# A change to a kernel

A Trainium2 kernel in raw Bass. Each change is traced through the code before it is run; then its result is given, and at the end why.

## The inputs

From the reference program:

~~~python
kernel_name = 'mk_adaln_d1_jaxref_r8_d2fa8e'
~~~

The reference program's inputs, by name, type and shape:

~~~text
L0_attn_x: float32 [2, 512, 256]
L0_attn_w_qkv: float32 [256, 768]
L0_attn_w_o: float32 [256, 256]
L0_attn_dw1: float32 [256, 1, 4, 128]
L0_attn_qkw: float32 [1, 4, 128, 4, 16]
L0_attn_dd_w: float32 [256, 1, 64]
L0_ffn_router_w: float32 [256, 8]
L0_ffn_gate_w: float32 [8, 256, 256]
L0_ffn_up_w: float32 [8, 256, 256]
L0_ffn_down_w: float32 [8, 256, 256]
L0_ffn_shared_gate_w: float32 [256, 256]
L0_ffn_shared_up_w: float32 [256, 256]
L0_ffn_shared_down_w: float32 [256, 256]
L0_c: float32 [2, 256]
L0_wmod: float32 [256, 1536]
~~~

## The kernel

This version passes the check below. Parts that the changes do not touch are left out, as marked.

~~~python
import concourse.bass as bass
from concourse import mybir
from contextlib import ExitStack, contextmanager
P = 128
F32 = mybir.dt.float32
BF16 = mybir.dt.bfloat16
ALU = mybir.AluOpType
ACT = mybir.ActivationFunctionType
AX = mybir.AxisListType
MASKED = 1e30
class Done:
    def __init__(self, sem):
        self.sem, self.base, self.n = sem, 0, 0
    def mark(self, ins, by=1):
        ins.then_inc(self.sem, by)
        self.n += by
        return self.base + self.n
    def now(self):
        return self.base + self.n
    def enter(self, var, per):
        saved = (self.base, self.n)
        self.base, self.n = self.base + self.n + var * per, 0
# ... lines 23 to 25 left out
        self.base, self.n = saved[0], saved[1] + times * per
def adaln_layer(nc, x, w_qkv, w_oT, dw1, qkw, dd_w, router_w, gate_w, up_w, down_w,
                shared_gate, shared_up, shared_down, cT, wmod, slots_in, slots_out, out):
    BT, D = x.shape
    B = cT.shape[1]
    T = BT // B
    NT = BT // P
    TI = T // P
    KT = D // P
    C, _, M4 = qkw.shape
    N = M4 // 4
    HD = D // N
    R = 2
    G = N // 4
# ... lines 40 to 43 left out
    QSCALE = -float(HD) ** -0.5
    LN_EPS, RMS_EPS = 1e-5, 1e-6
    TRI = [P * (t * (t + 1) // 2) for t in range(TI + 1)]
    TRK = [P * (TI * s - s * (s - 1) // 2) for s in range(TI + 1)]
    assert D == 256 and N == 16 and C == 4 and TI == 4 and F == D and E == 8
    assert NSLOT * P >= BT + E * (P - 1) and NSLOT % 4 == 0
    with ExitStack() as ctx:
        def sb(name, shape, dt=F32):
            return ctx.enter_context(nc.sbuf_tensor(name, shape, dt))
        def sem(name):
            return ctx.enter_context(nc.semaphore(name))
        bank = [ctx.enter_context(nc.psum_tensor(f"bank{i}", [P, 512], F32)) for i in range(8)]
        xs = sb("xs", [P, NT, D])
# ... lines 57 to 63 stand in the diff
        mean_var = sb("mean_var", [P, NT, 2])
        nw = sb("nw", [P, 3, 64])
        rstd = sb("rstd", [P, NT])
        rrms = sb("rrms", [P, 64])
        early = sb("early", [P, KT * 3 * D + KT * C * P])
# ... lines 69 to 72 left out
        woT_s = sb("woT_s", [P, KT, D])
# ... lines 74 to 76 left out
        DD = sb("DD", [P, NT, 64])
# ... lines 78 to 87 left out
        QW = part(R * KT, T)
# ... lines 89 to 92 left out
        HQ = sb("HQ", [P, R, TRI[TI]])
        HK = sb("HK", [P, R, TRK[TI]])
        Hp = early[:, :].rearrange("p (r n) -> p r n", r=R)
        O = sb("O", [P, TI, D])
        VK = sb("VK", [P, TI, N, 2, HD])
        QCg = sb("QCg", [P, T])
        KCg = sb("KCg", [P, T])
        Wq2 = sb("Wq2", [P, TI, R, 4])
        Wk2 = sb("Wk2", [P, TI, R, 4])
        DG = sb("DG", [P, 2, TI, R, 2, P])
        late4 = sb("late4", [P, 4096])
        Hk = late4[:, 0:R * TRK[TI]].rearrange("p (r n) -> p r n", r=R)
        VW = DG[:, 0, :, :, :, :].rearrange("p s r j c -> p s r (j c)")
        X = sb("X", [P, 4, T])
        Xf = X[:, :, :].rearrange("p a n -> p (a n)")
        XH = [Xf[:, 0:TRI[TI]], late4[:, R * TRK[TI]:R * TRK[TI] + TRI[TI]]]
        Y = sb("Y", [P, 2, T])
        YT = [Y[:, 1, 2 * P:3 * P], Y[:, 1, 0:2 * P], Xf[:, TRI[TI]:TRI[TI] + 3 * P], Y[:, 0, :]]
        hT = sb("hT", [P, 2, KT, P])
        ZT = [Y[:, 1, 3 * P:4 * P], late4[:, R * TRK[TI] + TRI[TI]:], Xf[:, TRI[TI] + 3 * P:TRI[TI] + 6 * P],
              hT[:, :, :, :].rearrange("p a k t -> p (a k t)")]
        PT = sb("PT", [P, 2, T])
        rowmin = sb("rowmin", [P, 4])
        rowsum = sb("rowsum", [P, 4])
        rsum = sb("rsum", [P, 4])
# ... lines 118 to 124 stand in the diff
        gh = late[:, 1024:2048].rearrange("p (a c t) -> p a c t", a=2, c=C)
        wmod_s = [QC[:, :, :].rearrange("p a b -> p (a b)")[:, 0:6 * D],
                  KC[:, :, :].rearrange("p a b -> p (a b)")[:, 0:6 * D]]
        stackv = late4
        stack = [stackv[:, 512 * i:512 * i + 512] for i in range(5)]
# ... lines 130 to 137 left out
        slot_y = PT[:, :, :].rearrange("p a (b d) -> p (a b) d", d=D)
        slot_xT = O[:, 0:2, :].rearrange("p s (k t) -> p s k t", k=KT)
# ... lines 140 to 145 left out
        before = sb("before", [P, P])
# ... lines 147 to 155 left out
        d_x, d_c, d_wm, d_w, d_out = (sem(n) for n in ("d_x", "d_c", "d_wm", "d_w", "d_out"))
        d_zero, d_gu, d_shared, d_scatter = sem("d_zero"), sem("d_gu"), sem("d_shared"), sem("d_scatter")
        d_slot = [sem(f"d_slot{i}") for i in range(RING)]
        d_y = [sem(f"d_y{i}") for i in range(RING)]
        d_back = [sem(f"d_back{i}") for i in range(NT)]
        dve_done, pool_done = sem("dve_done"), sem("pool_done")
        dve_step, pe_step, pool_step = sem("dve_step"), sem("pe_step"), sem("pool_step")
        pool_ready, ones_ready = sem("pool_ready"), sem("ones_ready")
        c_exp, c_ready, mod_mm, mod_copied = (sem(n) for n in ("c_exp", "c_ready", "mod_mm", "mod_copied"))
        var_ready, root_ready = sem("var_ready"), sem("root_ready")
        h_ready, hT_mm, hT_ready = sem("h_ready"), sem("hT_mm"), sem("hT_ready")
        dwh_mm, g_sq, g_arg, g_tanh, g_ready = (sem(n) for n in ("dwh_mm", "g_sq", "g_arg", "g_tanh", "g_ready"))
        proj_mm, proj_copied = sem("proj_mm"), sem("proj_copied")
# ... lines 169 to 176 stand in the diff
        hp_mm, hp_ready, hv_mm = sem("hp_mm"), sem("hp_ready"), sem("hv_mm")
        o_ready, oT_mm, oT_ready, ao_mm, x1_ready = (sem(n) for n in ("o_ready", "oT_mm", "oT_ready", "ao_mm", "x1_ready"))
        h2_ready, h2_mm, h2_T, r_mm, r_max = (sem(n) for n in ("h2_ready", "h2_mm", "h2_T", "r_mm", "r_max"))
        half_ready, one_ready, rank_mm, rows_scaled, route_ready, slot_known = (
            sem(n) for n in ("half_ready", "one_ready", "rank_mm", "rows_scaled", "route_ready", "slot_known"))
        xT_mm, xT_ready, y_ready, zeros_ready = sem("xT_mm"), sem("xT_ready"), sem("y_ready"), sem("zeros_ready")
        gu_mm, th_ready, hm_ready, hmT_mm, hmT_ready, dn_mm, dn_read, out_ready = (
            sem(n) for n in ("gu_mm", "th_ready", "hm_ready", "hmT_mm", "hmT_ready", "dn_mm", "dn_read", "out_ready"))
        C_LOGIT, C_PT, C_HP, C_ONE, C_E, C_X1 = 16, 8, 8, 1, 2, 1
        STEPS = 4 * TI
        T_LAG = 6
# ... lines 188 to 190 left out
        def counted(done, loop, times, per):
            with loop as var:
                saved = done.enter(var, per)
                yield var
                done.leave(saved, times, per)
        def run_groups(fori, step, lag):
            for k in range(lag):
                step(0, k, False)
            with fori(0, G - 1) as g:
                for k in range(lag, STEPS + lag):
                    step(g, k, False)
            for k in range(lag, STEPS + lag):
                step(G - 1, k, True)
        def bc(ap, axis, n):
            a = ap.unsqueeze(axis)
            shape = list(a.shape)
            shape[axis] = n
            return a.broadcast_to(shape)
# ... lines 209 to 213 left out
        def expert_weights(base, e=None):
# ... lines 215 to 233 left out
        def _(sp):
# ... lines 235 to 243 left out
            sp.dma_start(woT_s[:, :, :], w_oT.rearrange("(k p) n -> p k n", p=P)).then_inc(d_w, 16)
            sp.dma_start(rw_s[:, :, :], router_w.rearrange("(k p) n -> p k n", p=P)).then_inc(d_w, 16)
            sp.wait_ge(zeros_ready, 1)
            sp.dma_start(slots_in.rearrange("(a p) d -> p a d", p=P), bc(zeros, 1, NSLOT)).then_inc(d_zero, 16)
# ... lines 248 to 256 left out
            sp.wait_ge(pair_ready, B * G * 2 * TI + C_ONE)
            load_expert(shared_s, shared_gate, shared_up, shared_down, d_shared)
            for r in range(RING):
                sp.sem_inc(d_y[r], 16)
            with sp.Fori(0, NSLOT // RING) as i:
                for r in range(RING):
                    sp.wait_ge(y_ready, i * RING + (r + 1))
                    sp.dma_start(slots_out[bass.ds(i * (RING * P) + r * P, P), :], slot_y[:, r, :]).then_inc(d_y[r], 16)
            for t in range(NT):
                sp.wait_ge(out_ready, t + 1)
                sp.dma_start(out[P * t:P * (t + 1), :], xs[:, t, :]).then_inc(d_out, 16)
            sp.wait_ge(d_out, 16 * NT)
        @block.gpsimd
# ... lines 270 to 276 stand in the diff
                pool.affine_select(out=m[:, :], in_=m[:, :], compare_op=ALU.not_equal, fill=1.0,
                                   base=0, pattern=[[-1, P]], channel_multiplier=1)
            pool.affine_select(out=mask_b[:, :], in_=mask_b[:, :], compare_op=ALU.is_ge, fill=MASKED,
                               base=0, pattern=[[-1, P]], channel_multiplier=1)
# ... lines 281 to 295 left out
            pool.sem_inc(pair_ready, C_ONE)
            pool.sem_inc(vw_ready, C_ONE)
            pool.wait_ge(d_zero, 16)
            with pool.Fori(0, B) as b:
                pool.wait_ge(stack_act, (b + 1) * 3 * TI)
                pool.wait_ge(stack_dve, (b + 1) * 2 * TI)
                def prepare(g, p, s, after=None):
# ... lines 303 to 305 left out
                    else:
                        pool.wait_ge(term_ready, after)
                    if s == 0:
                        pool.wait_ge(logit_read, (b * G + g) * STEPS + (8 * p + 8 - STEPS + C_LOGIT))
                    pool.sem_inc(pool_step, 1)
# ... lines 311 to 315 left out
                    if s == 0:
                        pool.sem_inc(pool_step, 1)
# ... lines 318 to 329 left out
                pool.wait_ge(x1_ready, b * TI + C_X1)
                pool.sem_inc(pool_step, 1)
                pool.memset(Hk[:, :, :], 0.0)
                pool.memset(Hp[:, :, :], 0.0).then_inc(sums_clear, 1)
                def step(g, k, last):
                    def term(k):
                        t, m = at(k)
                        y = YT[t][:, 0:P * (t + 1)]
                        pool.wait_ge(prod_ready, (b * G + g) * STEPS + (k + 1))
                        pool.sem_inc(pool_step, 1)
                        pool.tensor_tensor(y, y, ZT[t][:, 0:P * (t + 1)], ALU.add).then_inc(term_ready, 1)
# ... lines 341 to 352 left out
                pool.wait_ge(logit_read, (b + 1) * G * STEPS - 8 + C_LOGIT)
# ... lines 354 to 366 left out
            with pool.Fori(0, NSLOT // RING - 1) as i:
                for r in range(RING):
                    pool.wait_ge(xT_mm, i * RING + (r + 1))
                    pool.dma_start(slot_x[:, r, :], slots_in[bass.ds(i * (RING * P) + (RING + r) * P, P), :]).then_inc(d_slot[r], 16)
            for r in range(RING):
                pool.wait_ge(d_y[r], 16 * (NSLOT // RING + 1))
            for t in range(NT):
                pool.indirect_dma_start(out=back[:, t, :], out_offset=None, in_=slots_out[:, :],
                                        in_offset=bass.IndirectOffsetOnAxis(ap=row_of[:, t:t + 1], axis=0)).then_inc(d_back[t], 16)
        @block.scalar
        def _(act):
            act.sem_inc(pt_ready, C_E)
            act.sem_inc(hmT_ready, C_E)
            act.sem_inc(xT_ready, C_E)
            act.sem_inc(proj_copied, C_E)
            act.wait_ge(d_c, 16)
            act.activation(c_e[:, 0, :], c_s[:, :], ACT.Exp, scale=-1.0).then_inc(c_exp, 1)
            for i in range(3 * B):
                act.wait_ge(mod_mm, i + 1)
                act.activation(mod[:, i // 3, 512 * (i % 3):512 * (i % 3) + 512], bank[i][:, :], ACT.Copy).then_inc(mod_copied, 1)
# ... lines 387 to 390 left out
            with act.Fori(0, B) as b:
                for t in range(TI):
                    tile, p = b * TI + t, t % 2
                    bk = bank[4 * p:4 * p + 4]
                    act.wait_ge(hT_mm, tile + 1)
                    act.activation(hT[:, p, :, :], bk[0][:, 0:D].rearrange("p (k t) -> p k t", k=KT), ACT.Copy).then_inc(hT_ready, 1)
                    act.wait_ge(dwh_mm, tile + 1)
                    act.activation(gl[:, p, :], bk[2][:, :], ACT.Square).then_inc(g_sq, 1)
# ... lines 399 to 405 left out
                    act.activation(W[:, tile, :], bk[3][:, 0:D], ACT.Copy, scale=0.5).then_inc(proj_copied, 1)
            root(1, 64)
            with act.Fori(0, B) as b:
                for t in range(TI):
                    tile = b * TI + t
                    act.wait_ge(stack_mm, tile * 5 + 1)
                    act.activation(QC[:, :, P * t:P * (t + 1)], bank[0][:, :].rearrange("p (a t) -> p a t", t=P), ACT.Copy).then_inc(stack_act, 1)
                    act.wait_ge(stack_mm, tile * 5 + 3)
                    act.activation(KC[:, :, P * t:P * (t + 1)], bank[2][:, :].rearrange("p (a t) -> p a t", t=P), ACT.Copy).then_inc(stack_act, 1)
                    act.wait_ge(stack_mm, tile * 5 + 5)
                    act.activation(QT[:, :, P * t:P * (t + 1)], bank[4][:, 0:2 * P].rearrange("p (a t) -> p a t", t=P), ACT.Copy)
                    act.activation(KTr[:, :, P * t:P * (t + 1)], bank[4][:, 2 * P:4 * P].rearrange("p (a t) -> p a t", t=P), ACT.Copy).then_inc(stack_act, 1)
                for t in range(TI):
                    for r in range(R):
                        n = 4 * t + 2 * r
                        act.wait_ge(hh_mm, b * 16 + (n + 1))
                        act.activation(HQ[:, r, TRI[t]:TRI[t + 1]], bank[n % 8][:, 0:P * (t + 1)], ACT.Copy).then_inc(hq_copied, 1)
                act.wait_ge(hq_copied, (b + 1) * 8)
                def step(g, k, last):
                    base = (b * G + g) * STEPS
                    def product(k):
                        t, m = at(k)
                        if k % 8 == 0:
                            act.wait_ge(w2_ready, (b * G + g) * 2 + (k // 8 + 1))
                        act.wait_ge(logit_read, base + (k - 3 + C_LOGIT))
                        act.activation(YT[t][:, 0:P * (t + 1)], HQ[:, 0, TRI[t]:TRI[t + 1]], ACT.Copy, scale=Wq2[:, t, 0, m:m + 1])
                        act.activation(ZT[t][:, 0:P * (t + 1)], HQ[:, 1, TRI[t]:TRI[t + 1]], ACT.Copy,
                                       scale=Wq2[:, t, 1, m:m + 1]).then_inc(prod_ready, 1)
                    def exponential(k):
                        t, m = at(k)
                        x = XH[m % 2][:, TRI[t]:TRI[t + 1]]
                        act.wait_ge(logit_read, base + (k + 1 + C_LOGIT))
                        act.activation(x, x, ACT.Exp, bias=rowmin[:, t:t + 1], scale=-1.0,
                                       accum_out=rowsum[:, t:t + 1]).then_inc(exp_done, 1)
                    def diagonal(k):
                        t, m = at(k)
                        act.wait_ge(rsum_ready, base + (k + 1))
                        act.activation(RD[:, m % 2 * TI + t, :], ident[:, :], ACT.Copy, scale=rsum[:, t:t + 1]).then_inc(rd_ready, 1)
                    def transposed(k):
                        s, m = at(k)
# ... lines 446 to 452 stand in the diff
                    if k >= 1 and (k - 1 < STEPS or not last):
                        diagonal(k - 1)
                    if k + 2 < STEPS or not last:
                        product(k + 2)
                    if k < STEPS or not last:
                        exponential(k)
# ... lines 459 to 470 stand in the diff
                act.activation(x2T[:, :, P * t:P * (t + 1)], bank[t % 2][:, 0:D].rearrange("p (k t) -> p k t", k=KT), ACT.Copy).then_inc(h2_T, 1)
            act.wait_ge(r_max, 1)
            act.activation(rbest[:, :], rbest[:, :], ACT.Tanh, scale=0.5).then_inc(half_ready, 1)
            def step(i, j, last):
                def slot_transposed(j):
                    act.wait_ge(xT_mm, i * RING + (j + 1))
                    act.wait_ge(gu_mm, i * RING + (NT + j - 1))
                    act.activation(slot_xT[:, j % 2, :, :], bank[6 + j % 2][:, 0:D].rearrange("p (k t) -> p k t", k=KT), ACT.Copy).then_inc(xT_ready, 1)
                def tanh(j):
                    act.wait_ge(gu_mm, i * RING + (NT + j + 1))
                    act.wait_ge(hm_ready, i * RING + (NT + j - 1 + C_E))
                    act.activation(Y[:, j % 2, 0:F], bank[j % 2][:, 0:F], ACT.Tanh, scale=0.5).then_inc(th_ready, 1)
                def hidden_transposed(j):
                    act.wait_ge(hmT_mm, i * RING + (NT + j + 1 + C_E))
                    act.wait_ge(dn_mm, i * RING + (NT + j - 1 + C_E))
                    act.activation(hT[:, j % 2, :, :], bank[2 + j % 2][:, 0:F].rearrange("p (k t) -> p k t", k=KT), ACT.Copy).then_inc(hmT_ready, 1)
                if j >= 0 and there(j, last):
                    slot_transposed(j)
                if there(j - 2, last):
                    hidden_transposed(j - 2)
                if there(j - 1, last):
                    tanh(j - 1)
            run_experts(act.Fori, step)
        @block.vector
        def _(dve):
            done = Done(dve_done)
            def wait(v):
                dve.wait_ge(dve_done, v)
# ... lines 499 to 504 stand in the diff
            dve.memset(ones[:, :], 1.0).then_inc(ones_ready, 1)
            dve.wait_ge(ones_ready, 1)
            dve.wait_ge(c_exp, 1)
            wait(done.mark(dve.tensor_scalar(c_e[:, 1, :], c_e[:, 0, :], 1.0, None, ALU.add)))
            wait(done.mark(dve.reciprocal(c_e[:, 2, :], c_e[:, 1, :])))
            wait(done.mark(dve.tensor_tensor(c_e[:, 0, :], c_e[:, 2, :], c_s[:, :], ALU.mult)))
            for i in range(KT * B):
                ins = dve.tensor_scalar(c_rows[i], ones[:, :], c_e[:, 0, i:i + 1], None, ALU.mult)
            ins.then_inc(c_ready, 1)
            def layernorm_stats():
# ... lines 515 to 520 left out
                dve.tensor_scalar(nw[:, 0, 0:NT], mean_var[:, :, 1], LN_EPS, None, ALU.add).then_inc(var_ready, 1)
            def rsqrt(i, n, r):
                dve.wait_ge(root_ready, i + 1)
                wait(done.mark(dve.reciprocal(r, nw[:, 1, 0:n])))
                wait(done.mark(dve.tensor_tensor(nw[:, 2, 0:n], r, r, ALU.mult)))
                wait(done.mark(dve.tensor_tensor(nw[:, 2, 0:n], nw[:, 2, 0:n], nw[:, 0, 0:n], ALU.mult)))
                wait(done.mark(dve.tensor_scalar(nw[:, 2, 0:n], nw[:, 2, 0:n], -0.5, 1.5, ALU.mult, ALU.add)))
                wait(done.mark(dve.tensor_tensor(r, r, nw[:, 2, 0:n], ALU.mult)))
# ... lines 529 to 534 left out
            for o in (2, 5):
# ... lines 536 to 540 left out
                wait(done.mark(dve.scalar_tensor_tensor(low, gate, -0.25, low, ALU.min, ALU.mult)))
                wait(done.mark(dve.tensor_tensor(gate, up, low, ALU.add)))
            def modulated(dst, tile, b, scale, shift):
                wait(done.mark(dve.tensor_scalar(dst, xs[:, tile, :], mean_var[:, tile, 0:1], rstd[:, bass.ds(tile, 1)], ALU.subtract, ALU.mult)))
                wait(done.mark(dve.tensor_tensor(dst, dst, mod[:, b, scale * D:(scale + 1) * D], ALU.mult)))
                return dve.tensor_tensor(dst, dst, mod[:, b, shift * D:(shift + 1) * D], ALU.add)
            PER = 3 * TI
            with dve.Fori(0, B) as b:
                saved = done.enter(b, PER)
                modulated(h[:, 0, :], b * TI, b, 1, 0).then_inc(h_ready, 1)
                for t in range(TI):
# ... lines 552 to 556 left out
                    wait(done.mark(dve.tensor_scalar(gl[:, p, :], gl[:, p, :], 0.044715, 1.0, ALU.mult, ALU.add)))
                    dve.tensor_tensor(gl[:, p, :], pre[:, :], gl[:, p, :], ALU.mult).then_inc(g_arg, 1)
                    dve.wait_ge(g_tanh, tile + 1)
                    dve.scalar_tensor_tensor(gh[:, p, :, :].rearrange("p c t -> p (c t)"), gl[:, p, :], 1.0, pre[:, :], ALU.add, ALU.mult).then_inc(g_ready, 1)
                done.leave(saved, B, PER)
            dve.wait_ge(proj_copied, NT + C_E)
            w1 = W[:, :, :].rearrange("p t (c i n) -> p (t c) (i n)", c=C, i=4)[:, :, 0:2 * N]
            wait(done.mark(dve.tensor_tensor(sq.rearrange("p (a b) -> p a b", b=2 * N), w1, w1, ALU.mult)))
            wait(done.mark(dve.tensor_reduce(nw[:, 0, :], sq.rearrange("p (a b) -> p a b", b=N), AX.X, ALU.add)))
            dve.tensor_scalar(nw[:, 0, :], nw[:, 0, :], 1.0 / N, RMS_EPS, ALU.mult, ALU.add).then_inc(var_ready, 1)
            rsqrt(1, 64, rrms[:, :])
            w1 = W[:, :, :].rearrange("p t (c i n) -> p (t c) i n", c=C, i=4)[:, :, 0:2, :]
            done.mark(dve.tensor_tensor(w1, w1, bc(rrms[:, :].rearrange("p (a i) -> p a i", i=2), 3, N), ALU.mult))
            for o in (0, 2 * N):
# ... lines 571 to 577 stand in the diff
                    tile = b * TI + t
                    w = weights_of(tile)
                    q3 = QK[:, tile, 0:D].rearrange("p (n h) -> p n h", n=N)
                    k3 = QK[:, tile, D:2 * D].rearrange("p (n h) -> p n h", n=N)
                    qc = stack[0].rearrange("p (n u h) -> p n u h", n=N, u=2)
                    kc = stack[2].rearrange("p (n u h) -> p n u h", n=N, u=2)
# ... lines 584 to 586 left out
                    dve.tensor_tensor(qc[:, :, 0, :], q3, bc(DD[:, tile, 0:N], 2, HD), ALU.mult)
                    dve.tensor_copy(qc[:, :, 1, :], q3).then_inc(stack_ready, 1)
                    for r in range(R):
                        ins = dve.tensor_tensor(stack[1][:, r * D:(r + 1) * D].rearrange("p (n h) -> p n h", n=N), q3, bc(w[:, 0, r, :], 2, HD), ALU.mult)
                    ins.then_inc(stack_ready, 1)
                    dve.tensor_copy(kc[:, :, 0, :], k3)
                    dve.tensor_tensor(kc[:, :, 1, :], k3, bc(DD[:, tile, N:2 * N], 2, HD), ALU.mult).then_inc(stack_ready, 1)
                    for r in range(R):
                        ins = dve.tensor_tensor(stack[3][:, r * D:(r + 1) * D].rearrange("p (n h) -> p n h", n=N), k3, bc(w[:, 1, r, :], 2, HD), ALU.mult)
                    ins.then_inc(stack_ready, 1)
                    v3 = V[:, tile, :].rearrange("p (n h) -> p n h", n=N)
                    dve.tensor_copy(VK[:, t, :, 0, :], v3)
                    done.mark(dve.tensor_tensor(VK[:, t, :, 1, :], v3, bc(DD[:, tile, 3 * N:4 * N], 2, HD), ALU.mult))
# ... lines 600 to 602 left out
                for s in range(TI):
                    for r in range(R):
# ... lines 605 to 608 left out
                dve.sem_inc(dve_step, 1)
                def step(g, k, last):
                    base = (b * G + g) * STEPS
                    def logits(k):
                        t, m = at(k)
                        dve.wait_ge(logit_mm, base + (k + 1))
                        dve.wait_ge(term_ready, base + (k + 1))
# ... lines 616 to 622 stand in the diff
                        t, m = at(k)
                        dve.wait_ge(exp_done, base + (k + 1))
                        dve.reciprocal(rsum[:, t:t + 1], rowsum[:, t:t + 1]).then_inc(rsum_ready, 1)
                    def weights(k):
                        t, m = at(k)
                        dve.wait_ge(rsum_ready, base + (k + 1))
                        dve.wait_ge(hp_added, base + (k - 3 + C_HP))
                        head = g * 4 + (m + k // STEPS * 4)
                        w = W[:, :, :].rearrange("p t w -> p (t w)")[:, bass.ds(b * (TI * C * M4) + head + (t * C * M4 + 2 * M4), 2 * N)]
                        dve.tensor_scalar(w1r[:, t, :], w[:, 0:N + 1:N], rsum[:, t:t + 1], None, ALU.mult).then_inc(w1r_ready, 1)
                    def query_sums(k):
                        t, m = at(k)
                        dve.wait_ge(w1r_ready, base + (k + 1))
                        dve.wait_ge(hp_added, base + (k - 3 + C_HP))
                        for r in range(R):
                            hp = Hp[:, r, TRI[t]:TRI[t + 1]]
                            ins = dve.scalar_tensor_tensor(hp, XH[m % 2][:, TRI[t]:TRI[t + 1]], w1r[:, t, r:r + 1], hp, ALU.mult, ALU.add)
                        ins.then_inc(hp_added, 1)
                    def key_sums(k):
                        s, m = at(k)
                        dve.wait_ge(pt_ready, base + (k + 1 + C_E))
                        dve.wait_ge(hk_added, base + (k - 3 + C_HP))
                        for r in range(R):
# ... lines 646 to 651 stand in the diff
                        logits(k)
                    if k >= 1 and (k - 1 < STEPS or not last):
                        if k == 1:
                            dve.wait_ge(sums_clear, b + 1)
# ... lines 656 to 682 stand in the diff
            rsqrt(2, NT, rstd[:, :])
            for t in range(NT):
                modulated(rows[:, t, :], t, t // TI, 4, 3).then_inc(h2_ready, 1)
            dve.wait_ge(r_mm, 1)
            wait(done.mark(dve.tensor_copy(rl[:, :, :], bank[2][:, 0:NT * E].rearrange("p (t e) -> p t e", e=E))))
            wait(done.mark(dve.tensor_reduce(rbest[:, :], rl[:, :, :], AX.X, ALU.max)))
            dve.tensor_tensor(rone[:, :, :], rl[:, :, :], bc(rbest[:, :], 2, E), ALU.is_equal).then_inc(r_max, 1)
            dve.wait_ge(r_max, 1)
            wait(done.mark(dve.tensor_scalar(rl[:, :, :], bc(eio[:, :], 1, NT), -float(E), None, ALU.add)))
            wait(done.mark(dve.tensor_tensor(rone[:, :, :], rone[:, :, :], rl[:, :, :], ALU.mult)))
            wait(done.mark(dve.tensor_reduce(rstd[:, :], rone[:, :, :], AX.X, ALU.min)))
            dve.tensor_tensor(rone[:, :, :], rl[:, :, :], bc(rstd[:, :], 2, E), ALU.is_equal).then_inc(one_ready, 1)
            dve.wait_ge(one_ready, 1)
            dve.wait_ge(half_ready, 1)
            wait(done.mark(dve.tensor_scalar(rbest[:, :], rbest[:, :], 0.5, 0.5, ALU.mult, ALU.add)))
            for t in range(NT):
                dve.tensor_scalar(rows[:, t, :], rows[:, t, :], rbest[:, t:t + 1], None, ALU.mult).then_inc(rows_scaled, 1)
# ... lines 700 to 703 left out
            wait(done.mark(dve.tensor_tensor(need, bc(rank[:, 0, :], 2, NT), bc(start_of[:, :], 1, E), ALU.is_gt)))
            wait(done.mark(dve.tensor_reduce(tiles_of[:, 0, :], need, AX.X, ALU.add)))
            prior = ecmp[:, 0:E * E].rearrange("p (e f) -> p e f", f=E)
            wait(done.mark(dve.tensor_tensor(prior, bc(tiles_of[:, 0, :], 1, E), below[:, :, :], ALU.mult)))
            wait(done.mark(dve.tensor_reduce(tiles_of[:, 1, :], prior, AX.X, ALU.add)))
            v = done.mark(dve.tensor_tensor(tiles_of[:, 2, :], tiles_of[:, 0, :], tiles_of[:, 1, :], ALU.add))
            wait(done.mark(dve.scalar_tensor_tensor(rank[:, :, :], bc(tiles_of[:, 1, :], 1, NT), float(P),
                                                    bank[3][:, 0:NT * E].rearrange("p (t e) -> p t e", e=E), ALU.mult, ALU.add)))
            wait(done.mark(dve.tensor_tensor(rank[:, :, :], rank[:, :, :], rone[:, :, :], ALU.mult)))
            wait(done.mark(dve.tensor_reduce(row_f[:, :], rank[:, :, :], AX.X, ALU.add)))
            dve.tensor_copy(row_of[:, :], row_f[:, :]).then_inc(route_ready, 1)
            ended = ecmp[:, :].rearrange("p (s e) -> p s e", e=E)
            wait(done.mark(dve.tensor_tensor(ended, bc(tiles_of[:, 2, :], 1, NSLOT), bc(slot_no[:, :], 2, E), ALU.is_le)))
            wait(done.mark(dve.tensor_reduce(slot_e[:, :], ended, AX.X, ALU.add)))
            dve.tensor_scalar(slot_expert[:, :], slot_e[:, :], float(E - 1), None, ALU.min).then_inc(slot_known, 1)
            def step(i, j, last):
                def hidden(j):
                    p = j % 2
                    dve.wait_ge(th_ready, i * RING + (NT + j + 1))
                    wait(done.mark(dve.scalar_tensor_tensor(Y[:, p, 0:F], Y[:, p, 0:F], 1.0, bank[p][:, 0:F], ALU.add, ALU.mult)))
                    dve.wait_ge(hmT_mm, i * RING + (NT + j - 1 + C_E))
                    dve.scalar_tensor_tensor(X[:, p, 0:F], bank[p][:, F:2 * F], 0.5, Y[:, p, 0:F], ALU.mult, ALU.mult).then_inc(hm_ready, 1)
                def output(j):
                    y = bank[4 + j % 2][:, 0:D]
                    dve.wait_ge(dn_mm, i * RING + (NT + j + 1 + C_E))
                    if j < 0:
                        t = NT + j
                        dve.tensor_tensor(ou[:, t % 2, :], y, mod[:, t // TI, 5 * D:6 * D], ALU.mult).then_inc(dn_read, 1)
                        dve.wait_ge(dn_read, t + 1 + C_E)
                        v = done.mark(dve.tensor_tensor(xs[:, t, :], xs[:, t, :], ou[:, t % 2, :], ALU.add))
                        wait(v)
                    else:
# ... lines 736 to 738 left out
                        dve.wait_ge(dn_read, i * RING + (NT + j + 1 + C_E))
                        dve.sem_inc(y_ready, 1)
# ... lines 741 to 744 left out
            def fori(lo, hi):
                return counted(done, dve.Fori(lo, hi), hi - lo, RING)
            run_experts(fori, step)
            for t in range(NT):
# ... lines 749 to 751 left out
                wait(done.mark(dve.tensor_tensor(ou[:, t % 2, :], back[:, t, :], mod[:, t // TI, 5 * D:6 * D], ALU.mult)))
                dve.tensor_tensor(xs[:, t, :], xs[:, t, :], ou[:, t % 2, :], ALU.add).then_inc(out_ready, 1)
        @block.tensor
        def _(pe):
            pe.sem_inc(pt_mm, C_PT)
            pe.sem_inc(pv_mm, C_E)
            pe.sem_inc(hmT_mm, C_E)
            pe.sem_inc(dn_mm, C_E)
# ... lines 760 to 769 left out
            with pe.Fori(0, B) as b:
                for t in range(TI):
                    tile, p = b * TI + t, t % 2
                    bk = bank[4 * p:4 * p + 4]
                    pe.wait_ge(h_ready, tile + 1)
                    pe.wait_ge(proj_copied, tile - 1 + C_E)
# ... lines 776 to 793 left out
            pe.wait_ge(proj_copied, NT + C_E)
            with pe.Fori(0, B) as b:
                for t in range(TI):
# ... lines 797 to 800 left out
                    for i in range(4):
                        pe.wait_ge(stack_ready, 4 * tile + i + 1)
                        for a in range(4):
                            mm = pe.transpose(bank[i][:, a * P:(a + 1) * P], stack[i][:, a * P:(a + 1) * P], ident[:, :])
                        mm.then_inc(stack_mm, 1)
                    for a in range(4):
                        mm = pe.transpose(bank[4][:, a * P:(a + 1) * P], stack[4][:, a * P:(a + 1) * P], ident[:, :])
# ... lines 808 to 810 left out
                for t in range(TI):
                    for r in range(R):
                        for side in range(2):
                            n = 4 * t + 2 * r + side
                            bk = bank[n % 8]
# ... lines 816 to 818 left out
                            for k in range(KT):
                                if side == 0:
                                    mm = pe.matmul(bk[:, 0:P * (t + 1)], QW[:, r * KT + k, P * t:P * (t + 1)], KTr[:, k, 0:P * (t + 1)], start=(k == 0), stop=(k == KT - 1))
                                else:
                                    mm = pe.matmul(bk[:, 0:P * (TI - t)], KW[:, r * KT + k, P * t:P * (t + 1)], QT[:, k, P * t:T], start=(k == 0), stop=(k == KT - 1))
                            mm.then_inc(hh_mm, 1)
# ... lines 825 to 842 stand in the diff
                                  start=True, stop=False, tile_position=(row, 0))
                        for s in range(t + 1):
                            for r in range(R):
                                off = TRK[s] + P * (t - s)
                                pe.matmul(bk[:, s * P:(s + 1) * P], HK[:, r, off:off + P], DG[:, p, s, r, j, :], start=False, stop=False)
                        pe.matmul(bk[:, t * P:(t + 1) * P], ident_b[:, :], mask_b[:, :], start=False, stop=True).then_inc(logit_mm, 1)
                    def transposes(k):
                        s, m = at(k)
# ... lines 851 to 867 stand in the diff
                    if k >= T_LAG and (k - T_LAG < STEPS or not last):
                        transposes(k - T_LAG)
                    if k >= T_LAG + 1:
                        values(k - T_LAG - 1)
                run_groups(pe.Fori, step, T_LAG + 1)
# ... lines 873 to 905 stand in the diff
                    pe.wait_ge(h2_T, t - 1)
                for k in range(KT):
                    mm = pe.transpose(bank[t % 2][:, k * P:(k + 1) * P], rows[:, t, k * P:(k + 1) * P], ident[:, :])
                mm.then_inc(h2_mm, 1)
# ... lines 910 to 915 left out
            def routing():
                flat = rone[:, :, :].rearrange("p t e -> p (t e)")
                pe.wait_ge(one_ready, 1)
                pe.matmul(bank[3][:, 0:NT * E], before[:, :], flat, start=True, stop=False, skip_group_check=True)
                for d in range(1, NT):
                    pe.matmul(bank[3][:, d * E:NT * E], ones[:, :], flat[:, 0:(NT - d) * E], start=False, stop=(d == NT - 1), skip_group_check=True)
                for t in range(NT):
                    mm = pe.matmul(bank[3][:, NT * E:(NT + 1) * E], ones[:, :], flat[:, t * E:(t + 1) * E], start=False, stop=(t == NT - 1), skip_group_check=True)
                mm.then_inc(rank_mm, 1)
            def step(i, j, last):
                def slot_transposes(j):
# ... lines 927 to 931 left out
                    pe.wait_ge(xT_ready, i * RING + (j - 1 + C_E))
# ... lines 933 to 937 left out
                def gate_up(j):
# ... lines 939 to 942 left out
                    else:
                        pe.wait_ge(xT_ready, i * RING + (j + 1 + C_E))
                        src, (w, _) = slot_xT[:, j % 2, :, :], expert_weights(big, expert_of(j))
                    pe.wait_ge(hm_ready, i * RING + (NT + j - 1 + C_E))
# ... lines 947 to 949 left out
                def hidden_transposes(j):
                    pe.wait_ge(hm_ready, i * RING + (NT + j + 1 + C_E))
                    pe.wait_ge(hmT_ready, i * RING + (NT + j - 1 + C_E))
# ... lines 953 to 957 left out
                def down(j):
                    _, w = expert_weights(shared_s) if j < 0 else expert_weights(big, expert_of(j))
                    pe.wait_ge(hmT_ready, i * RING + (NT + j + 1 + C_E))
                    pe.wait_ge(dn_read, i * RING + (NT + j - 1 + C_E))
# ... lines 962 to 1014 left out
~~~

## The check

Each version is built for the chip and then run in the instruction-level simulator with its race detector on. The run must end, and the outputs must be finite and agree with the reference within bounds. A version can fail by a data race, a semaphore race, a deadlock, NaN or inf, wrong values, a read of memory that it has not written, or a refusal by the build. The simulator fills memory that was never written with NaN and refuses most reads of bytes that still belong to an earlier tile.

## Change 1, to the kernel above

~~~diff
--- before.py
+++ after.py
@@ -57,7 +57,6 @@
         mod = sb("mod", [P, B, 6 * D])
         ident = sb("ident", [P, P])
         ident_b = sb("ident_b", [P, P], BF16)
-        zero_b = sb("zero_b", [P, P], BF16)
         mask_b = sb("mask_b", [P, P], BF16)
         ones = sb("ones", [P, P])
         stats = sb("stats", [P, NT, 6])
@@ -118,7 +117,7 @@
         w1r = sb("w1r", [P, TI, R])
         ou = sb("ou", [P, 2, D])
         c_rows = [Y[:, i // 2, D + P * (i % 2):D + P * (i % 2) + P] for i in range(KT * B)]
-        RD = O[:, :, :].rearrange("p a (b c) -> p (a b) c", b=2)
+        RD = sb("RD", [P, 2 * TI, P])
         h = Y[:, :, 0:D]
         late = DG[:, 1, :, :, :, :].rearrange("p a b c d -> p (a b c d)")
         gl = late[:, 0:1024].rearrange("p (a n) -> p a n", a=2)
@@ -169,8 +168,8 @@
         stack_ready, stack_mm, stack_act, stack_dve = (sem(n) for n in ("stack_ready", "stack_mm", "stack_act", "stack_dve"))
         hh_mm, hq_copied, hk_copied = sem("hh_mm"), sem("hq_copied"), sem("hk_copied")
         rows_ready, w2_ready, pair_ready, vw_ready = sem("rows_ready"), sem("w2_ready"), sem("pair_ready"), sem("vw_ready")
-        clear_mm, sums_clear, term_ready, rsum_ready, w1r_ready, rd_ready, hk_added = (
-            sem(n) for n in ("clear_mm", "sums_clear", "term_ready", "rsum_ready", "w1r_ready", "rd_ready", "hk_added"))
+        own_read, sums_clear, term_ready, rsum_ready, w1r_ready, rd_ready, hk_added = (
+            sem(n) for n in ("own_read", "sums_clear", "term_ready", "rsum_ready", "w1r_ready", "rd_ready", "hk_added"))
         logit_mm, logit_read, prod_ready = sem("logit_mm"), sem("logit_read"), sem("prod_ready")
         exp_done, hp_added = sem("exp_done"), sem("hp_added")
         pt_mm, pt_ready, pv_mm = sem("pt_mm"), sem("pt_ready"), sem("pv_mm")
@@ -270,7 +269,6 @@
         def _(pool):
             pool.memset(ident[:, :], 0.0)
             pool.memset(mask_b[:, :], 0.0)
-            pool.memset(zero_b[:, :], 0.0)
             pool.memset(ident_b[:, :], 0.0).then_inc(pool_done, 1)
             pool.wait_ge(pool_done, 1)
             for m in (ident, ident_b):
@@ -446,7 +444,7 @@
                         act.wait_ge(pt_mm, base + (k + 1 + C_PT))
                         act.wait_ge(pv_mm, base + (k - 1 + C_E))
                         act.wait_ge(hk_added, base + (k - 1 + C_HP))
-                        act.activation(PT[:, k % 2, 0:P * (TI - s)], bank[2 + k % 2][:, 0:P * (TI - s)], ACT.Copy).then_inc(pt_ready, 1)
+                        act.activation(PT[:, k % 2, 0:P * (TI - s)], bank[4 + k % 2][:, 0:P * (TI - s)], ACT.Copy).then_inc(pt_ready, 1)
                     if k == 0:
                         product(0)
                         product(1)
@@ -459,12 +457,17 @@
                     if k >= T_LAG:
                         transposed(k - T_LAG)
                 run_groups(act.Fori, step, T_LAG)
-                for t in range(TI):
-                    for r in range(R):
-                        act.wait_ge(hp_mm, b * 8 + (2 * t + r + 1))
-                        act.activation(X[:, r, 0:P * (t + 1)], bank[r][:, 0:P * (t + 1)], ACT.Copy).then_inc(hp_ready, 1)
-                    act.wait_ge(oT_mm, b * TI + t + 1)
-                    act.activation(hT[:, 0, :, :], bank[3][:, 0:D].rearrange("p (k t) -> p k t", k=KT), ACT.Copy).then_inc(oT_ready, 1)
+                for i in range(TI + 2):
+                    if i >= 2:
+                        t = i - 2
+                        act.wait_ge(oT_mm, b * TI + t + 1)
+                        act.activation(hT[:, t % 2, :, :], bank[6 + t % 2][:, D:2 * D].rearrange("p (k t) -> p k t", k=KT), ACT.Copy).then_inc(oT_ready, 1)
+                    if i < TI:
+                        if i >= 2:
+                            act.wait_ge(hv_mm, b * TI + i - 1)
+                        for r in range(R):
+                            act.wait_ge(hp_mm, b * 8 + (2 * i + r + 1))
+                            act.activation(X[:, i % 2 * 2 + r, 0:P * (i + 1)], bank[i % 2 * 2 + r][:, 0:P * (i + 1)], ACT.Copy).then_inc(hp_ready, 1)
             root(2, NT)
             for t in range(NT):
                 act.wait_ge(h2_mm, t + 1)
@@ -499,6 +502,7 @@
             dve.sem_inc(logit_read, C_LOGIT)
             dve.sem_inc(hp_added, C_HP)
             dve.sem_inc(hk_added, C_HP)
+            dve.sem_inc(own_read, C_E)
             dve.sem_inc(x1_ready, C_X1)
             dve.sem_inc(hm_ready, C_E)
             dve.sem_inc(dn_read, C_E)
@@ -571,7 +575,7 @@
                 v = done.mark(dve.tensor_scalar(DD[:, :, o:o + N], DD[:, :, o:o + N], 1.0, None, ALU.add))
             wait(v)
             dve.wait_ge(pool_ready, 1)
-            PER_B = TI + TI * 3
+            PER_B = TI + 2 * G + TI * 2
             with dve.Fori(0, B) as b:
                 saved_b = done.enter(b, PER_B)
                 for t in range(TI):
@@ -616,7 +620,7 @@
                         dve.wait_ge(pt_mm, base + (k - 7 + C_PT))
                         dve.wait_ge(hp_added, base + (k - 7 + C_HP))
                         dve.sem_inc(dve_step, 1)
-                        dve.tensor_tensor_reduce(out=XH[m % 2][:, TRI[t]:TRI[t + 1]], in0=bank[k % 2][:, 0:P * (t + 1)], in1=YT[t][:, 0:P * (t + 1)],
+                        dve.tensor_tensor_reduce(out=XH[m % 2][:, TRI[t]:TRI[t + 1]], in0=bank[k % 4][:, 0:P * (t + 1)], in1=YT[t][:, 0:P * (t + 1)],
                                                  scale=1.0, scalar=3e38, op0=ALU.add, op1=ALU.min,
                                                  accum_out=rowmin[:, t:t + 1]).then_inc(logit_read, 1)
                     def sum_inverted(k):
@@ -646,6 +650,13 @@
                             hk = Hk[:, r, TRK[s]:TRK[s + 1]]
                             ins = dve.scalar_tensor_tensor(hk, PT[:, k % 2, 0:P * (TI - s)], weight(b, s, 3, r, g * 4 + (m + k // STEPS * 4)), hk, ALU.mult, ALU.add)
                         ins.then_inc(hk_added, 1)
+                    def own_outputs(p):
+                        n0 = g * 4 + 2 * p
+                        own = bank[6 + p][:, 0:TI * 4 * HD].rearrange("p (t j u h) -> p t j u h", t=TI, j=2, u=2)
+                        o = O[:, :, bass.ds(n0 * HD, 2 * HD)].rearrange("p t (j h) -> p t j h", j=2)
+                        dve.wait_ge(pv_mm, base + (8 * p + 8 + C_E))
+                        wait(done.mark(dve.tensor_tensor(o, own[:, :, :, 0, :], bc(DD[:, bass.ds(b * TI, TI), bass.ds(n0 + 2 * N, 2)], 3, HD), ALU.mult)))
+                        dve.tensor_tensor(o, own[:, :, :, 1, :], o, ALU.add).then_inc(own_read, 1)
                     if k >= 1 and (k - 1 < STEPS or not last):
                         sum_inverted(k - 1)
                     if k < STEPS or not last:
@@ -656,27 +667,40 @@
                         weights(k - 1)
                         query_sums(k - 1)
                     if k >= T_LAG + 1:
-                        key_sums(k - T_LAG - 1)
-                run_groups(dve.Fori, step, T_LAG + 1)
-                for t in range(TI):
-                    tile = b * TI + t
+                        if k - T_LAG - 1 < STEPS or not last:
+                            key_sums(k - T_LAG - 1)
+                        if (k - T_LAG - 1) % 8 == 0 and k > 8:
+                            own_outputs((k - T_LAG - 1) // 8 - 1)
+                def fori(lo, hi):
+                    return counted(done, dve.Fori(lo, hi), hi - lo, 2)
+                run_groups(fori, step, T_LAG + 2)
+                def combine(t):
+                    tile, p = b * TI + t, t % 2
                     w = weights_of(tile)
-                    own = bank[4 + t][:, :].rearrange("p (n u h) -> p n u h", n=N, u=2)
-                    o3 = O[:, t, :].rearrange("p (n h) -> p n h", n=N)
                     dve.wait_ge(hv_mm, tile + 1)
-                    done.mark(dve.tensor_tensor(o3, own[:, :, 0, :], bc(DD[:, tile, 2 * N:3 * N], 2, HD), ALU.mult))
                     for r in range(R):
                         ins = dve.tensor_tensor(ou[:, r, :].rearrange("p (n h) -> p n h", n=N),
-                                                bank[2][:, r * D:(r + 1) * D].rearrange("p (n h) -> p n h", n=N),
+                                                bank[4 + p][:, r * D:(r + 1) * D].rearrange("p (n h) -> p n h", n=N),
                                                 bc(w[:, 2, 2 + r, :], 2, HD), ALU.mult)
                     wait(done.mark(ins))
-                    dve.tensor_tensor(o3, own[:, :, 1, :], o3, ALU.add).then_inc(o_ready, 1)
+                    dve.tensor_tensor(O[:, t, :], bank[6 + p][:, 0:D], O[:, t, :], ALU.add).then_inc(o_ready, 1)
                     dve.tensor_tensor(ou[:, 0, :], ou[:, 0, :], ou[:, 1, :], ALU.add).then_inc(o_ready, 1)
                     dve.wait_ge(o_ready, tile * 3 + 2)
                     dve.tensor_tensor(O[:, t, :], O[:, t, :], ou[:, 0, :], ALU.add).then_inc(o_ready, 1)
+                    dve.wait_ge(o_ready, tile * 3 + 3)
+                def residual(t):
+                    tile, p = b * TI + t, t % 2
                     dve.wait_ge(ao_mm, tile + 1)
-                    wait(done.mark(dve.tensor_tensor(ou[:, 0, :], bank[3][:, D:2 * D], mod[:, b, 2 * D:3 * D], ALU.mult)))
+                    wait(done.mark(dve.tensor_tensor(ou[:, 0, :], bank[6 + p][:, 0:D], mod[:, b, 2 * D:3 * D], ALU.mult)))
                     dve.tensor_tensor(xs[:, tile, :], xs[:, tile, :], ou[:, 0, :], ALU.add).then_inc(x1_ready, 1)
+                    dve.wait_ge(x1_ready, tile + 1 + C_X1)
+                wait(done.now())
+                dve.wait_ge(own_read, (b + 1) * G * 2 + C_E)
+                for i in range(TI + 1):
+                    if i < TI:
+                        combine(i)
+                    if i >= 1:
+                        residual(i - 1)
                 done.leave(saved_b, B, PER_B)
             dve.wait_ge(x1_ready, NT + C_X1)
             layernorm_stats()
@@ -825,18 +849,15 @@
                 pe.wait_ge(hq_copied, (b + 1) * 8)
                 pe.wait_ge(hk_copied, (b + 1) * 8)
                 pe.sem_inc(pe_step, 1)
-                for t in range(TI):
-                    for a in range(4):
-                        mm = pe.matmul(bank[4 + t][:, a * P:(a + 1) * P], zero_b[:, :], ident_b[:, :], start=(a == 0), stop=(a == 3), skip_group_check=True)
                 def step(g, k, last):
                     base = (b * G + g) * STEPS
                     def logits(k):
                         t, m = at(k)
                         row, p, j = 32 * m, m // 2, m % 2
-                        bk = bank[k % 2]
+                        bk = bank[k % 4]
                         if k % 8 == 0:
                             pe.wait_ge(pair_ready, (b * G + g) * (2 * TI) + ((k // 8 + 1) * TI + C_ONE))
-                        pe.wait_ge(logit_read, base + (k - 1 + C_LOGIT))
+                        pe.wait_ge(logit_read, base + (k - 3 + C_LOGIT))
                         pe.sem_inc(pe_step, 1)
                         pe.matmul(bk[:, 0:P * (t + 1)], QCg[row:row + 32, P * t:P * (t + 1)],
                                   KCg[row:row + 32, 0:P * (t + 1)],
@@ -851,17 +872,21 @@
                         pe.wait_ge(rd_ready, base + (k - s + TI))
                         pe.wait_ge(pt_ready, base + (k - 1 + C_E))
                         for t in range(s, TI):
-                            mm = pe.matmul(bank[2 + k % 2][:, (t - s) * P:(t - s + 1) * P], XH[m % 2][:, TRI[t] + s * P:TRI[t] + (s + 1) * P],
+                            mm = pe.matmul(bank[4 + k % 2][:, (t - s) * P:(t - s + 1) * P], XH[m % 2][:, TRI[t] + s * P:TRI[t] + (s + 1) * P],
                                            RD[:, m % 2 * TI + t, :], start=True, stop=True)
                         mm.then_inc(pt_mm, 1)
                     def values(k):
                         s, m = at(k)
                         pe.wait_ge(pt_ready, base + (k + 1 + C_E))
                         head = g * 4 + (m + k // STEPS * 4)
+                        p, j = m // 2, m % 2
+                        if s == 0 and j == 0:
+                            pe.wait_ge(own_read, (b * G + g) * 2 + (k // 8 - 1 + C_E))
+                            pe.sem_inc(pe_step, 1)
                         for t in range(s, TI):
-                            mm = pe.matmul(bank[4 + t][:, bass.ds(head * (2 * HD), 2 * HD)], PT[:, k % 2, (t - s) * P:(t - s + 1) * P],
+                            mm = pe.matmul(bank[6 + p][:, (t * 2 + j) * 2 * HD:(t * 2 + j + 1) * 2 * HD], PT[:, k % 2, (t - s) * P:(t - s + 1) * P],
                                            VK[:, s, bass.ds(head, 1), :, :].rearrange("p a u h -> p (a u h)"),
-                                           start=False, stop=(s == t), skip_group_check=True)
+                                           start=(s == 0 and t == 0 and j == 0), stop=(s == t), skip_group_check=True)
                         mm.then_inc(pv_mm, 1)
                     if k < STEPS or not last:
                         logits(k)
@@ -873,33 +898,47 @@
                 pe.wait_ge(hp_added, (b + 1) * G * STEPS + C_HP)
                 pe.wait_ge(hk_added, (b + 1) * G * STEPS + C_HP)
                 pe.wait_ge(vw_ready, b + 1 + C_ONE)
-                for t in range(TI):
-                    tile = b * TI + t
-                    if t > 0:
-                        pe.wait_ge(x1_ready, tile + C_X1)
+                pe.wait_ge(own_read, (b + 1) * G * 2 + C_E)
+                def sums_transposes(t):
+                    if t >= 2:
+                        pe.wait_ge(hp_ready, b * 8 + 2 * t - 2)
                     for r in range(R):
                         for s in range(t + 1):
-                            mm = pe.transpose(bank[r][:, s * P:(s + 1) * P], Hp[:, r, TRI[t] + s * P:TRI[t] + (s + 1) * P], ident[:, :])
+                            mm = pe.transpose(bank[t % 2 * 2 + r][:, s * P:(s + 1) * P], Hp[:, r, TRI[t] + s * P:TRI[t] + (s + 1) * P], ident[:, :])
                         mm.then_inc(hp_mm, 1)
+                def sums_values(t):
+                    p = t % 2
                     pe.wait_ge(hp_ready, b * 8 + (2 * t + 2))
+                    if t >= 2:
+                        pe.wait_ge(x1_ready, b * TI + (t - 1 + C_X1))
                     for r in range(R):
                         for s in range(t + 1):
-                            mm = pe.matmul(bank[2][:, r * D:(r + 1) * D], X[:, r, s * P:(s + 1) * P],
-                                           VK[:, s, :, 0, :], start=(s == 0), stop=(s == t))
-                    own = bank[4 + t][:, :].rearrange("p (n u h) -> p n u h", n=N, u=2)[:, :, 1, :]
+                            pe.matmul(bank[4 + p][:, r * D:(r + 1) * D], X[:, p * 2 + r, s * P:(s + 1) * P],
+                                      VK[:, s, :, 0, :], start=(s == 0), stop=(s == t))
                     for r in range(R):
                         for s in range(t + 1):
                             off = TRK[s] + P * (t - s)
-                            mm = pe.matmul(own, Hk[:, r, off:off + P], VW[:, s, r, :], start=False, stop=(r == R - 1 and s == t), skip_group_check=True)
+                            mm = pe.matmul(bank[6 + p][:, 0:D], Hk[:, r, off:off + P], VW[:, s, r, :], start=(r == 0 and s == 0), stop=(r == R - 1 and s == t))
                     mm.then_inc(hv_mm, 1)
-                    pe.wait_ge(o_ready, (tile + 1) * 3)
+                def output_transposes(t):
+                    pe.wait_ge(o_ready, (b * TI + t + 1) * 3)
                     for k in range(KT):
-                        mm = pe.transpose(bank[3][:, k * P:(k + 1) * P], O[:, t, k * P:(k + 1) * P], ident[:, :])
+                        mm = pe.transpose(bank[6 + t % 2][:, D + k * P:D + (k + 1) * P], O[:, t, k * P:(k + 1) * P], ident[:, :])
                     mm.then_inc(oT_mm, 1)
-                    pe.wait_ge(oT_ready, tile + 1)
+                def projection(t):
+                    pe.wait_ge(oT_ready, b * TI + t + 1)
                     for k in range(KT):
-                        mm = pe.matmul(bank[3][:, D:2 * D], hT[:, 0, k, :], woT_s[:, k, :], start=(k == 0), stop=(k == KT - 1))
+                        mm = pe.matmul(bank[6 + t % 2][:, 0:D], hT[:, t % 2, k, :], woT_s[:, k, :], start=(k == 0), stop=(k == KT - 1))
                     mm.then_inc(ao_mm, 1)
+                for i in range(TI + 2):
+                    if i < TI:
+                        sums_transposes(i)
+                    if i >= 2:
+                        output_transposes(i - 2)
+                    if 1 <= i < TI + 1:
+                        sums_values(i - 1)
+                    if i >= 2:
+                        projection(i - 2)
             for t in range(NT):
                 pe.wait_ge(h2_ready, t + 1)
                 if t >= 2:
~~~

### Trace

**Step 1. Hunks in order.**
- `zero_b` is removed.
- `RD` becomes its own buffer [P, 8, 128] instead of a view of `O`.
- `clear_mm` is replaced by `own_read`.
- The Pool memset of `zero_b` is gone.
- ACT `transposed` reads bank 4 + k%2.
- The ACT tail is pipelined over i = 0..5, with X slots i%2*2+r, banks 0..3 and hT[t%2].
- DVE seeds `own_read` with C_E and changes `PER_B`. Its logits read bank k%4.
- DVE gains `own_outputs`, a lag of 8, and `combine`/`residual`.
- PE drops the zero matmuls. Logits use bank k%4, transposes banks 4/5 and values banks 6/7.
- The PE tail is split into four pipelined functions.

**Step 2. Space and names.** RD costs 8·128·4 = 4096 bytes per partition and `zero_b` returns 256. Many allocations are left out, so the total cannot be formed. The printed ones are large, so this stays a residual risk. PSUM still has eight banks. The printed uses of `zero_b` were its memset and the zero matmuls, both removed. `clear_mm` has no printed use.

**Step 3. Logit banks.** PE logits(k) waits `logit_read >= base + k-3+16`, so k-3 reads are done, meaning indices up to k-4. That is the last user of bank k%4. Since 16 % 4 = 0, the mapping survives a group change: k=16 of one group is k=0 of the next, both bank 0. Before the first group, `hq_copied` and `hk_copied` drain all eight banks.

**Step 4. Transposes and RD.** transposes(k) waits `pt_ready >= base+k-1+2`, so transposed(k-2) has left bank 4+k%2. Could diagonal(k) overwrite an RD slot still being read? The wait `k - s + TI` shows four steps per head, so the slot's last reader is transposes(k-8). diagonal(k) follows rsum(k), exp(k) and the DVE read of logits(k). That read waited `pt_mm >= base+(k-7+8)`, so transposes(k-8) is complete. Ordered.

**Step 5. Accumulation bits in banks 6/7.** For p=0 the order is k=0..3 (j=0), then k=4..7 (j=1). At k=0, t=0 starts and clears the bank's bits. Columns for t=1..3 are written without start onto clear bits, so they overwrite. At k=4, j=1 columns are also still clear and get overwritten. Later s adds to set bits. The PSUM page of the Trainium skill describes exactly this idiom: start only on the bank's first matmul, with disjoint columns. Columns reach (3·2+1)·32+32 = 256, all written before the DVE read.

**Step 6. own_read counts.** Let Gi = b*G+g. values(0) waits 2Gi+1, so 2Gi-1 real reads are done: the previous group's p=0. values(8) waits 2Gi+2, so 2Gi reads: the previous group's p=1. First trip: waits of 1 and 2 against a seed of 2 pass. For b=1 the count is 10 and the first wait is 9. PE and DVE never share bank 6 or 7 here.

**Step 7. DVE schedule.** Lag 8: the prologue is k=0..7, where key_sums(0) runs at k=7 and `k > 8` bars own_outputs. The body is k=8..23: key_sums(1..16), own_outputs(0) at 15, own_outputs(1) at 23. It waits pv_mm for 8 or 16 values. In the last group key_sums(16) is guarded off. No head is dropped or doubled.

**Step 8. Can k=23 deadlock?** key_sums(16) needs ACT transposed(16), which needs PE transposes(16) at PE k=22, values(14) and key_sums(14); all come earlier. transposes(16) needs diagonal(19), hence DVE sum_inverted(19) at k=20. PE waits directly on own_outputs(1) at next-group values(8), PE k=15. Before it, DVE at 23 needs only next-group logits(7), PE k=7. No cycle.

**Step 9. done counts.** Per group two marks, over G=4: eight. Tail: one in combine and one in residual per t. TI + 2G + 2TI matches `PER_B`. The inner loop is counted with times 3 and per 2, then the last group adds 2. In own_outputs the product is waited for before the add reads it, which meets the read-after-write warning.

**Step 10. own_outputs operands.** `own[:,:,:,0,:]`, `o` and the broadcast DD are all [P,4,2,16], three free dims. Each instruction has a single PSUM input. Heads n0 = 4g+2p and 4g+2p+1 match m = 2p+j. O columns n0·16 match the old (n h) order, and DD at 2N+n0 is the old weight.

**Step 11. Tail on PE and ACT.** sums_transposes(2) waits hp_ready 2: both t=0 copies have left banks 0/1. For t=3 the wait is 4. ACT at i=2 waits hv_mm 1 before rewriting X[0:2], and at i=3 hv_mm 2 before X[2:4]. X[2:4] overlaps YT[2] and ZT[2]; their readers precede DVE logits reads, and PE's `hp_added` wait comes before hp_mm. The `hT[t%2]` copy for t=2 waits oT_mm 3, issued after projection(0); PE matmuls complete in order.

**Step 12. Tail banks 6/7.** PE waits the full own_read before the tail. combine(0) reads bank 6[0:256]. output_transposes(0) waits o_ready 3, then writes 256..511, and projection(0) waits for ACT's copy. sums_values(2) reuses banks 4 and 6 after x1_ready 2, the seed plus residual(0); t=3 waits 3, residual(1). The matmuls between these touch the other pair's banks.

**Step 13. Tail liveness and `ou`.** DVE runs combine0, combine1, residual0, combine2, residual1, and so on. At PE i=2, sums_values(1) and projection(0) feed combine1 and residual0. At i=3, sums_values(2) waits for residual0, already supplied. At i=4, sums_values(3) waits for residual1, fed by projection(1) at i=3. ACT copies hp for t=3 at i=3, before PE needs hp_ready 8. `ou` is shared, but combine ends on o_ready 3t+3 and residual ends on x1_ready, so each use closes before the next.

**Step 14. Next b.** DVE has waited the last x1_ready before stack_ready, so PE's next transposes follow every tail bank read. Old sums are VW's 256 columns in (n h) order; adding them from bank 6+p to O gives the same total as before.

**Step 15. Weighing.** No fault was found. The riskiest new access is the start-once accumulation and reuse of banks 6/7, closed by `pe.wait_ge(own_read, (b * G + g) * 2 + (k // 8 - 1 + C_E))`. What remains is the unseen SBUF total and unseen uses of the removed names. The forecast is a pass.

Verdict before the run: it passes the check (chance of passing: 83 in 100).

### Result

The version passed the check.

## Why change 1 passed

A near version deadlocked:

~~~text
DeadlockException: Deadlock detected!
simulate(): machine quiescent with 9 timeline(s) still parked — deadlock:
  Core 0: ACT waits for DVE, DVE waits for ACT.
  The program has branches, so an instruction said to be still to come may never run.
  Core 0: ACT is stuck at I-1408 (Activation, kernel.py:447): hk_added (Sem165) is 39 and must be >= 40. DVE I-2858 (TensorScalarPtr, kernel.py:651) adds 1 on each pass of its loop, and DVE is stuck in that loop at I-2911; 30 more instructions would add to it.
[cut]
~~~

From that version to this one:

~~~diff
--- before.py
+++ after.py
@@ -668,5 +668,5 @@
                         query_sums(k - 1)
                     if k >= T_LAG + 1:
-                        if k - T_LAG - 1 < STEPS:
+                        if k - T_LAG - 1 < STEPS or not last:
                             key_sums(k - T_LAG - 1)
                         if (k - T_LAG - 1) % 8 == 0 and k > 8:
@@ -937,9 +937,7 @@
                         output_transposes(i - 2)
                     if 1 <= i < TI + 1:
-                        sums_values(i - 1) if i < 3 else None
+                        sums_values(i - 1)
                     if i >= 2:
                         projection(i - 2)
-                    if 3 <= i < TI + 1:
-                        sums_values(i - 1)
             for t in range(NT):
                 pe.wait_ge(h2_ready, t + 1)
~~~

The easiest place to break was the hand-over between groups. DVE now runs with `T_LAG + 2` = 8, so the prologue runs `key_sums(0)` for group 0 only. Each body pass covers k = 8..23, hence `key_sums(1)` to `key_sums(16)`, where 16 is the next group's 0. `if k - T_LAG - 1 < STEPS or not last:` keeps that call in every group but the last.

The near version had only `< STEPS`, so it lost one call at each boundary. Its count for `hk_added` is the seed 8, plus 16 from group 0, plus 15 from group 1: 39, as the message prints. In group 2, `base` is 32 and ACT `transposed(1)` waits `base + (k - 1 + C_HP)` = 40. The call that would supply it, DVE `key_sums(1)`, waits `pt_ready` 36, which `transposed(1)` itself must raise from 35. That is the ACT/DVE cycle; that I-2911 is this wait is likely, since the message does not show it. One lost call fits the slack of the ACT wait, the second does not. The second hunk only moves `sums_values` ahead of `projection` at i = 3 and 4 in PE's tail, which runs after the group loop, so it has no part in a stop in group 2. The rule comes from the code's counts and the message.

The other new risk, one start per bank 6/7, follows the PSUM page's idiom, and the new `own_read` wait orders the reuse.

On a chip. No chip run of this version is shown, and a pass in the simulator leaves that open.

The trace in hindsight. Step 7 decided it: it counted `key_sums(1..16)` in the body and the guard in the last group, exactly what the near version loses. Step 8 closed the liveness of that call, with one false phrase: "DVE at 23 needs only next-group logits(7)". That pass also waits `term_ready`, `pt_mm`, `exp_done`, `pt_ready` and, for `own_outputs(1)`, `pv_mm`; the absence of a cycle still holds. Step 11 says that the readers of `YT[2]` and `ZT[2]` precede the DVE logits reads, but the DVE logits instruction itself reads `YT[2]`, and `X[2]` also overlaps the end of `XH[0]`; PE's full `hp_added` wait and its own program order, before `hp_mm`, still cover all those readers. The other numbers recount correctly. Step 2's SBUF total and the unseen uses of `zero_b` and `clear_mm` rested on left-out lines; the pass settles both for this build.

To carry over. When a software-pipelined engine's lag grows past the lag of one of its stages, count that stage's calls over the prologue, one body pass and the last pass, and check that the next group's first call is kept except in the last.
